# A change to a kernel

A Trainium2 kernel in raw Bass. Each change is traced through the code before it is run; then its result is given, and at the end why.

## The inputs

From the reference program:

~~~python
kernel_name = 'mk_sandwich_d1_jaxref_r4_1c79d3'
~~~

The reference program's inputs, by name, type and shape:

~~~text
L0_attn_hidden_states: float32 [4, 1024, 256]
L0_attn_Wq: float32 [256, 256]
L0_attn_Wk: float32 [256, 256]
L0_attn_fc1_w: float32 [16, 1]
L0_attn_fc1_b: float32 [16]
L0_attn_fc2_w: float32 [256, 16]
L0_attn_fc2_b: float32 [256]
L0_ffn_gate_w: float32 [256, 8]
L0_ffn_gate_b: float32 [8]
L0_ffn_w1: float32 [8, 256, 1024]
L0_ffn_b1: float32 [8, 1024]
L0_ffn_w2: float32 [8, 1024, 256]
L0_ffn_b2: float32 [8, 256]
~~~

## The kernel

This version passes the check below. Parts that the changes do not touch are left out, as marked.

~~~python
from contextlib import ExitStack
import numpy as np
import concourse.bass as bass
from concourse import mybir
F32 = mybir.dt.float32
F32R = mybir.dt.float32r
BF16 = mybir.dt.bfloat16
I32 = mybir.dt.int32
U32 = mybir.dt.uint32
ALU = mybir.AluOpType
ACT = mybir.ActivationFunctionType
AX_X = mybir.AxisListType.X
P = 128
EPS = 1e-5
RSQRT_MAGIC = float(0x5F3759DF)
MASKED = -1e30
B, L, D = 4, 1024, 256
NT = B * L
KC = D // P
TB = L // P
TT = NT // P
INNER = 16
HK = INNER + 1
HID = 64
NE, F = 8, 1024
FC = F // P
TM = 256
TPE = NT // TM
MAXG = 2 * NT // TM + NE
SG = 4
STEPS = TT // SG
PAIRS = STEPS // 2
REGION = NT + TM
XW = D + 4
ONE = 1
C_END, C_TILES, C_ROW = 0, NE, 2 * NE
TAB = MAXG + 2 * TPE + 1
C_ALL = C_ROW + TAB
BATCH_SENT = 2 * TB * 16
SENT_FIRST = TB
RSQRT_LINKS = 10
LN1_LINKS = 1 + RSQRT_LINKS
ROPE_LINKS = 3
HID_LINKS = 3
MID_LINKS = RSQRT_LINKS + 1 + 1 + RSQRT_LINKS
FIRST = 6
ROUTE_LINKS = 11
def hold(eng, sem, value, passed):
    eng.wait_ge(sem, value)
    eng.sem_inc(passed, 1)
class Chain:
    def __init__(self, eng, sem, done, links, passed=None):
        self.eng, self.sem, self.done, self.links, self.n, self.passed = eng, sem, done, links, 0, passed
# ... lines 54 to 59 left out
    def end(self):
        assert self.n == self.links, (self.n, self.links)
def rsqrt(ch, out, var, work):
    dve = ch.eng
    v, y, t = work
    ch(dve.tensor_scalar(v, var, EPS, None, ALU.add))
    ch(dve.tensor_scalar(y.bitcast(I32), v.bitcast(I32), -0.5, RSQRT_MAGIC, ALU.mult, ALU.add))
    ch(dve.tensor_tensor(t, y, y, ALU.mult))
    ch(dve.tensor_tensor(t, t, v, ALU.mult))
    ch(dve.tensor_scalar(out, t, 0.375, -1.25, ALU.mult, ALU.add))
    ch(dve.tensor_tensor(t, t, out, ALU.mult))
    ch(dve.scalar_tensor_tensor(out=y, in0=t, scalar=1.875, in1=y, op0=ALU.add, op1=ALU.mult))
    ch(dve.tensor_tensor(t, y, y, ALU.mult))
    ch(dve.scalar_tensor_tensor(out=t, in0=t, scalar=-0.5, in1=v, op0=ALU.mult, op1=ALU.mult))
    ch(dve.scalar_tensor_tensor(out=out, in0=t, scalar=1.5, in1=y, op0=ALU.add, op1=ALU.mult))
def build(nc, x_in, wqT, wkT, fc1_w, fc1_b, fc2_wT, fc2_b, low_rows, gate_w, gate_b, w1, b1T, w2, b2,
# ... lines 76 to 78 left out
    sorted_x = nc.dram_tensor("sorted_x", [NE * REGION, XW], F32).ap()
    sum_y = nc.dram_tensor("sum_y", [NT + TM, D], F32).ap()
    with ExitStack() as ctx:
        def sb(name, shape, dt, c=ctx):
            return c.enter_context(nc.sbuf_tensor(name, shape, dt))
        def sem(name, c=ctx):
            return c.enter_context(nc.semaphore(name))
        x_all = sb("x_all", [P, TT, D], F32)
        attn_shift = sb("attn_shift", [P, TT], F32)
        ident = sb("ident", [P, P], F32)
        b2_all = sb("b2_all", [P, NE, D], F32)
        b1_all = sb("b1_all", [P, NE, FC], F32)
# ... lines 91 to 99 left out
        xt = sb("xt", [P, TM // P, XW], F32)
# ... lines 101 to 105 left out
        passed = sem("passed")
# ... lines 107 to 120 left out
        def split_on_act(act, e, par, loads):
            if type(e) is not int or e > 0:
                act.wait_ge(b1_taken, e)
            act.wait_ge(weights_in[par], loads * 32)
            act.activation(w_hi[par][:, 0, :], w_stage[par][:, 0, :], ACT.Copy).then_inc(w_hi_ready[0], 1)
            act.activation(b1_now[par][:], b1_all[:, bass.ds(e, 1), :].rearrange("p e c -> p (e c)"),
                           ACT.Copy).then_inc(b1_taken, 1)
        def split_on_dve(dve, e, par, loads):
            dve.wait_ge(weights_in[par], loads * 32)
            dve.tensor_copy(w_hi[par][:, 1, :], w_stage[par][:, 1, :]).then_inc(w_hi_ready[1], 1)
            low_part(dve, e, par, 0)
        with ExitStack() as actx:
            def sa(name, shape, dt):
                return sb(name, shape, dt, actx)
            def pa(name, shape, dt):
                return actx.enter_context(nc.psum_tensor(name, shape, dt))
            def sm(name):
                return sem(name, actx)
# ... lines 139 to 146 left out
            fc1w = sa("fc1w", [P, INNER], F32)
            fc1b = sa("fc1b", [P, INNER], F32)
            fc2 = sa("fc2", [P, D], F32)
            fc2_hi = sa("fc2_hi", [P, D], F32R)
            fc2_parts = sa("fc2_parts", [P, D], F32R)
            lowrow = sa("lowrow", [P, 1], F32)
            gatew = sa("gatew", [P, KC, NE], F32)
            gateb = sa("gateb", [NE, 1], F32)
# ... lines 155 to 157 left out
            fill = sa("fill", [P, TM // P, XW], F32)
            fill_i = sa("fill_i", [P, TM // P], I32)
            stats = sa("stats", [P, TB, 6], F32)
            mv = sa("mv", [P, TB, 2], F32)
            rstd = sa("rstd", [P, TB], F32)
            shift = sa("shift", [P, TB], F32)
            nwork = sa("nwork", [P, 3, TB], F32)
            xn = sa("xn", [P, TB, D], F32)
            xT_hi = sa("xT_hi", [P, KC, L], F32R)
            xT_lo = sa("xT_lo", [P, KC, L], F32R)
# ... lines 168 to 171 left out
            probs = sa("probs", [P, L], BF16)
            osum = sa("osum", [P, TB], F32)
            hid16 = sa("hid16", [P, TB, INNER], F32)
            hid = sa("hid", [P, TB, HID], F32)
            hidT = sa("hidT", [P, TB // 2, P], F32R)
            mstats = sa("mstats", [P, TB, 6], F32)
            mmv = sa("mmv", [P, TB, 2], F32)
            mrstd = sa("mrstd", [P, 2, TB], F32)
            mshift = sa("mshift", [P, TB], F32)
            mwork = sa("mwork", [P, 3, TB], F32)
            x3T = sa("x3T", [P, KC, L], F32)
            wqk = x3T[:].rearrange("p k n -> p (k n)")[:, 0:KC * 2 * D].rearrange("p (k i d) -> p k i d", k=KC, i=2)
# ... lines 184 to 209 left out
            pWord = pP[0:1, 0, 0:P]
            pRank = pP[:, 1, 0:TB * NE]
            pTot = pP[:, 1, TB * NE:2 * TB * NE]
            x_first = [sm("x_first0"), sm("x_first1")]
            x_second = sm("x_second")
            x_rest = sm("x_rest")
            ident_in = sm("ident_in")
# ... lines 217 to 234 left out
            summed = sm("summed")
            mid_link = sm("mid_link")
            hid_link = sm("hid_link")
            attn_measured = sm("attn_measured")
            attn_aggregated = sm("attn_aggregated")
            hid_ready = sm("hid_ready")
            hid_turned = sm("hid_turned")
            hidT_ready = sm("hidT_ready")
# ... lines 243 to 267 left out
            CONSTS = 6 + 12
            with nc.Block() as block:
# ... lines 270 to 338 left out
                def _(act):
                    act.sem_inc(gexp_ready, ONE)
                    def norm_x(b):
                        act.wait_ge(xn_stats, b + 1)
                        act.wait_ge(xn_turned, b * 4)
                        for t in range(TB):
                            act.activation(xn[:, t, :], x_all[:, b * TB + t, :], ACT.Identity, bias=shift[:, t:t + 1],
                                           scale=rstd[:, t:t + 1]).then_inc(xn_ready, 1)
                    def turn_hi(b):
                        act.wait_ge(projected, b * 8)
                        for n in range(2 * KC):
# ... lines 350 to 360 left out
                    def sum_exps(b, tiles):
                        act.wait_ge(hid_ready, b + ONE)
                        for t in tiles:
                            act.wait_ge(scored, b * TB + t + 1)
                            act.wait_ge(summed, b * TB + t)
                            n = (t + 1) * P
                            act.activation(probs[:, 0:n],
                                           pS[:, 2 * (t % 2):2 * (t % 2) + 2, :].rearrange("p b n -> p (b n)")[:, 0:n],
                                           ACT.Exp, scale=1.0 / D ** 0.5,
                                           accum_out=osum[:, t:t + 1]).then_inc(summed, 1)
                    def take_hid(c):
                        act.wait_ge(hid_turned, c + 1 + ONE)
                        act.activation(hidT[:].rearrange("p g n -> p (g n)"), pT[:, 0, :],
                                       ACT.Copy).then_inc(hidT_ready, 1)
                    def norm_x3(c):
                        act.wait_ge(x3_stats, c + 1)
                        act.wait_ge(rows_left, c + ONE)
                        for h in range(2):
                            for t in range(4 * h, 4 * h + 4):
                                act.activation(xrow[:, t, 0:D], x_all[:, c * TB + t, :], ACT.Identity,
                                               bias=mshift[:, t:t + 1],
                                               scale=mrstd[:, 1, t:t + 1]).then_inc(x3_ready, 1)
                            for k in range(KC):
                                act.wait_ge(x3_turned, c * 4 + KC * h + k + 1)
                                act.activation(x3T[:, k, h * 512:(h + 1) * 512], pT[:, k, :],
# ... lines 386 to 396 left out
                    take_qk(0, 0)
                    act.wait_ge(consts_in, 16 * CONSTS)
                    split_on_act(act, 0, 0, 1)
                    sum_exps(0, range(TB))
                    with act.Fori(0, B - 1) as j:
                        take_hid(j)
                        norm_x(j + 1)
# ... lines 404 to 414 left out
                def _(pe):
# ... lines 416 to 426 left out
                            mm.then_inc(xn_turned, 1)
                    def project(b, routed):
                        pe.wait_ge(ranks_read, routed + ONE)
                        for n in range(8):
                            h, i, m = n // 4, (n // 2) % 2, n % 2
                            pe.wait_ge(xT_ready, b * 4 + 2 * (h + 1))
                            if n >= 2:
                                pe.wait_ge(qk_ready, b * 8 + n - 1)
                            tok = slice(h * 512, (h + 1) * 512)
                            mo = slice(m * P, (m + 1) * P)
                            for k in range(KC):
                                for w, x in ((wqk_lo, xT_hi), (wqk_hi, xT_hi), (wqk_hi, xT_lo)):
                                    mm = pe.matmul(pP[:, n % 2, :], w[:, k, i, mo], x[:, k, tok],
                                                   start=(k == 0 and w is wqk_lo), stop=(k == KC - 1 and x is xT_lo))
                            mm.then_inc(projected, 1)
                    def score(b, tiles):
                        pe.wait_ge(attn_added, b * TB)
                        for t in tiles:
                            if t == tiles[0]:
                                pe.wait_ge(roped, 2 * b + (1 if tiles[-1] < TB // 2 else 2))
                            if t >= 2:
                                pe.wait_ge(summed, b * TB + t - 1)
                            keys = (t + 1) * P
                            for a in range(0, keys, 512):
                                n = min(512, keys - a)
                                bank = pS[:, 2 * (t % 2) + a // 512, :]
                                last = a + n == keys
                                for m in range(KC):
                                    mm = pe.matmul(bank[:, 0:n], qkr[:, 0, m, t * P:(t + 1) * P],
                                                   qkr[:, 1, m, a:a + n], start=(m == 0), stop=(m == KC - 1 and not last))
                                if last:
                                    mm = pe.matmul(bank[:, n - P:n], identb[:], mask[:], start=False, stop=True)
                            mm.then_inc(scored, 1)
                    def attention_mlp(c):
                        pe.wait_ge(hid_ready, c + 1 + ONE)
                        for g in range(TB // 2):
                            mm = pe.transpose(pT[:, 0, g * P:(g + 1) * P],
                                              hid[:, 2 * g:2 * g + 2, :].rearrange("p t h -> p (t h)"), ident[:])
                        mm.then_inc(hid_turned, 1)
                        pe.wait_ge(hidT_ready, c + 1)
                        pe.wait_ge(summed, (c + 1) * TB)
                        for g in range(TB // 2):
                            for j in range(2):
                                rows = slice(HID * j, HID * j + 3 * HK)
                                mm = pe.matmul(pA[:, 4 * j + g, :], hidT[rows, g, :], fc2_parts[rows, :],
                                               start=True, stop=True)
                            if g % 2 == 1:
                                mm.then_inc(mlp_done, 1)
                    def gate(c, fronts):
                        for h in range(2):
                            for k in range(KC):
# ... lines 478 to 506 left out
                    project(0, 0)
                    pe.wait_ge(tables_in, 64)
                    pe.wait_ge(pool_set, 8)
                    pe.wait_ge(set_up, 8)
                    score(0, range(TB // 2))
                    score(0, range(TB // 2, TB))
                    with pe.Fori(0, B - 1) as j:
                        attention_mlp(j)
                        turn_x(j + 1)
                        project(j + 1, j)
# ... lines 517 to 526 left out
                def _(dve):
                    dve.sem_inc(hid_ready, ONE)
                    dve.sem_inc(ranks_read, ONE)
                    def measure_x(b, tiles=range(TB)):
                        for t in tiles:
                            s = dve.bn_stats(stats[:, t, :], x_all[:, b * TB + t, :])
                        if tiles[-1] == TB - 1:
                            s.then_inc(x_measured, 1)
                    def scale_x(b):
                        hold(dve, x_measured, b + 1, passed)
                        ch = Chain(dve, ln1_link, b, LN1_LINKS, passed)
                        for t in range(TB):
                            s = dve.bn_aggr(mv[:, t, :], stats[:, t, :])
                        ch(s)
                        dve.wait_ge(xn_ready, b * TB)
                        rsqrt(ch, rstd[:], mv[:, :, 1], [nwork[:, i, :] for i in range(3)])
                        dve.scalar_tensor_tensor(out=shift[:], in0=mv[:, :, 0], scalar=-1.0, in1=rstd[:],
                                                 op0=ALU.mult, op1=ALU.mult).then_inc(xn_stats, 1)
                        ch.end()
                    def turn_lo(b, pieces=range(2 * KC)):
                        for n in pieces:
                            h, k = n // KC, n % KC
                            dve.wait_ge(xT_hi_ready, b * 4 + n + 1)
                            tok = slice(h * 512, (h + 1) * 512)
                            dve.tensor_tensor(xT_lo[:, k, tok], pT[:, n % 2, :], xT_hi[:, k, tok].bitcast(F32),
                                              ALU.subtract).then_inc(xT_ready, 1)
                    def rope(call, b, taken, n0, n1):
                        dve.wait_ge(qk_ready, taken)
                        dve.wait_ge(scored, b * TB)
                        n = n1 - n0
                        co = cos_sb[:, n0:n1].rearrange("p (o n) -> p o n", o=1).to_broadcast([P, 2, n])
                        si = sin_sb[:, n0:n1].rearrange("p (o n) -> p o n", o=1).to_broadcast([P, 2, n])
                        ch = Chain(dve, rope_link, call, ROPE_LINKS)
                        for m, op in ((0, ALU.subtract), (1, ALU.add)):
                            dve.tensor_tensor(rope_a[:, :, 0:n], qk[:, :, m, n0:n1], co, ALU.mult)
                            ch(dve.tensor_tensor(rope_b[:, :, 0:n], qk[:, :, 1 - m, n0:n1], si, ALU.mult))
                            last = dve.tensor_tensor(qkr[:, :, m, n0:n1], rope_a[:, :, 0:n], rope_b[:, :, 0:n], op)
                            if m == 0:
                                ch(last)
                        ch.end()
                        last.then_inc(roped, 2 * n // L)
                    def hidden(c):
                        dve.wait_ge(summed, (c + 1) * TB)
                        dve.wait_ge(hid_turned, c + ONE)
                        ch = Chain(dve, hid_link, c, HID_LINKS)
                        ch(dve.tensor_tensor(hid16[:], osum[:].rearrange("p (t o) -> p t o", o=1).to_broadcast([P, TB, INNER]),
                                             fc1w[:].rearrange("p (o i) -> p o i", o=1).to_broadcast([P, TB, INNER]),
                                             ALU.mult))
                        ch(dve.tensor_tensor(hid16[:], hid16[:],
                                             fc1b[:].rearrange("p (o i) -> p o i", o=1).to_broadcast([P, TB, INNER]),
                                             ALU.add))
                        hi, lo, hi2 = (hid[:, :, HK * i:HK * i + INNER].bitcast(F32R) for i in range(3))
                        dve.tensor_scalar(hi2, hid16[:], 0.0, None, ALU.max)
                        ch(dve.tensor_scalar(hi, hid16[:], 0.0, None, ALU.max))
                        dve.scalar_tensor_tensor(out=lo, in0=hid16[:], scalar=0.0, in1=hi.bitcast(F32),
                                                 op0=ALU.max, op1=ALU.subtract).then_inc(hid_ready, 1)
                        ch.end()
                    def stats_attn(c):
                        for g in range(TB // 2):
                            if g % 2 == 0:
                                dve.wait_ge(mlp_done, c * (TB // 4) + g // 2 + 1)
                            for j in range(2):
                                s = dve.bn_stats(mstats[:, 2 * g + j, :], pA[:, 4 * j + g, :])
                        s.then_inc(attn_measured, 1)
                    def aggregate():
                        for t in range(TB):
                            s = dve.bn_aggr(mmv[:, t, :], mstats[:, t, :])
                        return s
                    def aggregate_attn(c):
                        hold(dve, attn_measured, c + 1, passed)
                        aggregate().then_inc(attn_aggregated, 1)
                    def mid(c):
                        work = [mwork[:, i, :] for i in range(3)]
                        ch = Chain(dve, mid_link, c, MID_LINKS, passed)
                        dve.wait_ge(attn_aggregated, c + 1)
                        rsqrt(ch, mrstd[:, 0, :], mmv[:, :, 1], work)
                        dve.scalar_tensor_tensor(out=attn_shift[:, bass.ds(c * TB, TB)], in0=mmv[:, :, 0], scalar=-1.0,
                                                 in1=mrstd[:, 0, :], op0=ALU.mult, op1=ALU.mult)
                        for t in range(TB):
                            xt = x_all[:, c * TB + t, :]
                            s = dve.scalar_tensor_tensor(out=xt, in0=pA[:, 4 * (t % 2) + t // 2, :],
                                                         scalar=mrstd[:, 0, t:t + 1], in1=xt,
                                                         op0=ALU.mult, op1=ALU.add).then_inc(attn_added, 1)
                        hold(dve, attn_added, (c + 1) * TB, passed)
                        for t in range(TB):
                            s = dve.bn_stats(mstats[:, t, :], x_all[:, c * TB + t, :])
                        ch(s, own=True)
                        ch(aggregate())
                        rsqrt(ch, mrstd[:, 1, :], mmv[:, :, 1], work)
                        dve.wait_ge(x3_ready, c * TB)
                        dve.scalar_tensor_tensor(out=mshift[:], in0=mmv[:, :, 0], scalar=-1.0, in1=mrstd[:, 1, :],
                                                 op0=ALU.mult, op1=ALU.mult).then_inc(x3_stats, 1)
                        ch.end()
                    def route(c):
                        ch = Chain(dve, route_link, c, ROUTE_LINKS, passed)
# ... lines 622 to 659 left out
                        dve.tensor_tensor(xrow[:, :, D + 3], gexp[:], xrow[:, :, D + 2],
                                          ALU.mult).then_inc(rows_ready, 1)
                        ch.end()
                    def steer_table():
                        n = [0]
                        def ch(ins):
                            n[0] += 1
                            ins.then_inc(steer_link, 1)
                            dve.wait_ge(steer_link, n[0])
                        end, count, tiles, incl, base, keep = (cnt[:, i, 0:NE] for i in range(6))
                        ch(dve.tensor_copy(end, carry[:, :, TB]))
                        dve.tensor_copy(steer[:, C_END:C_END + NE], end[0:1, :]).then_inc(ends_ready, 1)
                        done = gm[:, 4, :]
                        dve.tensor_scalar(done, carry[:, :, 0], -float(TM), None, ALU.add)
                        dve.memset(keep, 1.0)
                        ch(dve.scalar_tensor_tensor(out=count, in0=iota_e[:], scalar=-float(REGION), in1=end,
                                                    op0=ALU.mult, op1=ALU.add))
                        ch(dve.tensor_scalar(cnt_i[:, 0, :], count, float(TM - 1), None, ALU.add))
                        ch(dve.tensor_scalar(cnt_i[:, 1, :], cnt_i[:, 0, :], int(np.log2(TM)), None,
                                             ALU.arith_shift_right))
                        ch(dve.tensor_copy(tiles, cnt_i[:, 1, :]))
                        ch(dve.tensor_tensor_scan(incl, keep, tiles, 0.0, ALU.mult, ALU.add))
                        ch(dve.tensor_tensor(base, incl, tiles, ALU.subtract))
                        dve.scalar_tensor_tensor(out=steer[:, C_TILES:C_TILES + NE], in0=base[0:1, :], scalar=32.0,
                                                 in1=tiles[0:1, :], op0=ALU.mult, op1=ALU.add)
                        g = ids[:, 0:1]
                        mine, row, late, tmp = (gm[:, i, :] for i in range(4))
                        dve.tensor_scalar(mine, base, g, None, ALU.is_le)
                        ch(dve.tensor_scalar(tmp, base, g, None, ALU.subtract))
                        dve.scalar_tensor_tensor(out=mine, in0=incl, scalar=g, in1=mine, op0=ALU.is_gt, op1=ALU.mult)
                        ch(dve.tensor_scalar(tmp, tmp, -float(TM), None, ALU.mult))
                        ch(dve.scalar_tensor_tensor(out=row, in0=iota_e[:], scalar=float(REGION), in1=tmp,
                                                    op0=ALU.mult, op1=ALU.add))
                        ch(dve.tensor_tensor(late, row, done, ALU.is_gt))
                        ch(dve.scalar_tensor_tensor(out=row, in0=row, scalar=2.0, in1=late, op0=ALU.mult, op1=ALU.add))
                        ch(dve.tensor_tensor(row, row, mine, ALU.mult))
                        ch(dve.tensor_reduce(gcol[:, 0:2], gm[:, 0:2, :], AX_X, ALU.add))
                        dve.tensor_scalar(gcol[:, 2:3], gcol[:, 0:1], -1.0, 1.0, ALU.mult, ALU.add)
                        ch(dve.tensor_scalar(gcol[:, 3:4], end[:, 0:1], 2.0, 1.0, ALU.mult, ALU.add))
                        dve.scalar_tensor_tensor(out=gword[:], in0=gcol[:, 2:3], scalar=gcol[:, 3:4],
                                                 in1=gcol[:, 1:2], op0=ALU.mult, op1=ALU.add).then_inc(words_ready, 1)
                        dve.wait_ge(words_turned, 1)
                        dve.tensor_copy(steer[:, C_ROW:C_ROW + TAB], pWord[:, 0:TAB]).then_inc(steer_ready, 1)
# ... lines 703 to 712 left out
                    for i in range(0, 3, 2):
                        at = HK * i + INNER
                        dve.tensor_scalar(hid[:, :, at], hid[:, :, HID - 1], 1.0, None, ALU.add)
                    dve.tensor_copy(ids[:], ids_i[:])
                    dve.memset(scan_keep[:], 1.0)
                    dve.tensor_copy(iota_e[:], iota_i[:]).then_inc(set_up, 1)
                    dve.wait_ge(set_up, 3)
# ... lines 720 to 726 left out
                    dve.wait_ge(tables_in, 64)
                    rope(0, 0, 4, 0, L // 2)
                    dve.wait_ge(consts_in, 16 * CONSTS)
                    for j in range(2):
                        rows = slice(HID * j, HID * j + 3 * HK)
                        dve.tensor_copy(fc2_hi[rows, :], fc2[rows, :]).then_inc(set_up, 1)
                    dve.wait_ge(set_up, 6)
                    for j in range(2):
                        rows = slice(HID * j, HID * j + 3 * HK)
                        dve.scalar_tensor_tensor(out=fc2_parts[rows, :], in0=fc2_hi[rows, :].bitcast(F32),
                                                 scalar=lowrow[rows, 0:1], in1=fc2[rows, :],
                                                 op0=ALU.mult, op1=ALU.add).then_inc(set_up, 1)
                    rope(1, 0, 8, L // 2, L)
                    split_on_dve(dve, 0, 0, 1)
                    dve.wait_ge(x_rest, 16 * (B - 2))
                    def batch(j, more):
                        hidden(j)
                        if more:
                            measure_x(j + 2)
                        stats_attn(j)
                        turn_lo(j + 1, range(0, 2))
                        aggregate_attn(j)
                        turn_lo(j + 1, range(2, 4))
                        mid(j)
                        rope(j + 2, j + 1, (j + 2) * 8, 0, L)
                        if more:
                            scale_x(j + 2)
                        route(j)
                    with dve.Fori(0, B - 2) as j:
                        batch(j, True)
                    batch(B - 2, False)
                    hidden(B - 1)
                    stats_attn(B - 1)
                    aggregate_attn(B - 1)
                    mid(B - 1)
                    route(B - 1)
                    steer_table()
        y_sum = [sb(f"y_sum{s}", [P, SG, D], F32) for s in range(2)]
# ... lines 765 to 768 left out
        with ExitStack() as ectx:
            def se(name, shape, dt):
                return sb(name, shape, dt, ectx)
            def pe_sum(name, shape, dt):
                return ectx.enter_context(nc.psum_tensor(name, shape, dt))
            def sm(name):
                return sem(name, ectx)
# ... lines 776 to 807 left out
            TAG_LINKS = 4
# ... lines 809 to 881 left out
                    def turn_hi(g):
                        act.wait_ge(tile_turned, g + 1)
                        act.activation(xeT_hi[:], pX[:], ACT.Copy).then_inc(xeT_hi_ready, 1)
# ... lines 885 to 942 left out
                    def turn_lo(g):
                        dve.wait_ge(xeT_hi_ready, g + 1)
                        dve.tensor_tensor(xeT_lo[:], pX[:], xeT_hi[:].bitcast(F32), ALU.subtract).then_inc(xeT_ready, 1)
                        dve.wait_ge(tile_in, 16 * (g + 1))
                        dve.tensor_copy(tag[:], xt[:, :, D:XW]).then_inc(tag_saved, 1)
# ... lines 948 to 982 left out
        with ExitStack() as octx:
            def so(name, shape, dt):
                return sb(name, shape, dt, octx)
            def sm(name):
                return sem(name, octx)
# ... lines 988 to 998 left out
            last_normed = sm("last_normed")
            last_ready = sm("last_ready")
            stored = sm("stored")
            OUT_LINKS = 3 + RSQRT_LINKS
            out_tiles = out_rows.rearrange("(t p) d -> p t d", p=P)
            def residual(eng, s, normed, count, done):
                eng.wait_ge(normed, count)
                eng.tensor_tensor(z[s][:], z[s][:], x_all[:, s * SG:(s + 1) * SG, :], ALU.add).then_inc(done, 1)
            with nc.Block() as block:
# ... lines 1008 to 1019 left out
                def _(dve):
                    for v in range(PAIRS):
# ... lines 1022 to 1029 left out
                            last = dve.bn_aggr(fmv[:, t, :], fstats[:, t, :])
                        ch(last)
                        rsqrt(ch, frstd[:, two], fmv[:, :, 1], [fwork[:, i, :] for i in range(3)])
                        ch(dve.scalar_tensor_tensor(out=fshift[:, two], in0=fmv[:, :, 0], scalar=-1.0,
                                                    in1=frstd[:, two], op0=ALU.mult, op1=ALU.mult))
                        ch.end()
                        dve.tensor_tensor(fshift[:, two], fshift[:, two], attn_shift[:, two], ALU.add).then_inc(out_stats, 1)
                    s = STEPS - 1
                    dve.wait_ge(out_stats, PAIRS)
                    for t in range(SG):
# ... lines 1040 to 1055 left out
                def _(pool):
                    for s in range(STEPS - 1):
                        residual(pool, s, out_normed, s + 1, out_ready)
def low_rows():
    at = np.arange(P) % HID // HK
# ... lines 1061 to 1064 left out
    row, col = np.arange(P)[:, None], np.arange(P)[None, :]
# ... lines 1066 to 1072 left out
def kernel(**inputs):
# ... lines 1074 to 1095 left out
    args = [nc.dram_tensor(k, v.shape, mybir.dt.from_np(v.dtype), kind="ExternalInput").ap() for k, v in arrays.items()]
    args.append(nc.dram_tensor("out", [B, L, D], F32, kind="ExternalOutput").ap())
# ... lines 1098 to 1101 left out
~~~

## The check

Each version is built for the chip and then run in the instruction-level simulator with its race detector on. The run must end, and the outputs must be finite and agree with the reference within bounds. A version can fail by a data race, a semaphore race, a deadlock, NaN or inf, wrong values, a read of memory that it has not written, or a refusal by the build. The simulator fills memory that was never written with NaN and refuses most reads of bytes that still belong to an earlier tile. The race detector takes semaphore waits and drains, with what follows from them, as order. Queue order serves between TensorE's matmuls and transposes, except in the row-tile case below; on another engine it does not order a compute instruction's write after an earlier compute instruction's read, whatever the distance. It also counts as data races, when nothing orders them, two engines on one PSUM bank and 32-partition quadrant, reads included; two matmuls from different row tiles of one tiling mode into one bank and quadrant; and two Pool instructions in which different Q7 cores both read or both write the same 16 partitions, the cores being counted from each operand's start partition. A wait on an engine's compute instruction covers its earlier compute instructions. Most reads of SBUF or PSUM bytes last written under another tensor's name are refused, padding included.

## Change 1, to the kernel above

~~~diff
--- before.py
+++ after.py
@@ -21,6 +21,7 @@
 TT = NT // P
 INNER = 16
 HK = INNER + 1
+HQ = INNER + 2
 HID = 64
 NE, F = 8, 1024
 FC = F // P
@@ -42,7 +43,7 @@
 LN1_LINKS = 1 + RSQRT_LINKS
 ROPE_LINKS = 3
 HID_LINKS = 3
-MID_LINKS = RSQRT_LINKS + 1 + 1 + RSQRT_LINKS
+MID_LINKS = 2 + RSQRT_LINKS + 1 + 1 + RSQRT_LINKS
 FIRST = 6
 ROUTE_LINKS = 11
 def hold(eng, sem, value, passed):
@@ -62,7 +63,7 @@
 def rsqrt(ch, out, var, work):
     dve = ch.eng
     v, y, t = work
-    ch(dve.tensor_scalar(v, var, EPS, None, ALU.add))
+    ch(dve.tensor_scalar(v, var, 0.0, EPS, ALU.max, ALU.add))
     ch(dve.tensor_scalar(y.bitcast(I32), v.bitcast(I32), -0.5, RSQRT_MAGIC, ALU.mult, ALU.add))
     ch(dve.tensor_tensor(t, y, y, ALU.mult))
     ch(dve.tensor_tensor(t, t, v, ALU.mult))
@@ -84,7 +85,6 @@
         def sem(name, c=ctx):
             return c.enter_context(nc.semaphore(name))
         x_all = sb("x_all", [P, TT, D], F32)
-        attn_shift = sb("attn_shift", [P, TT], F32)
         ident = sb("ident", [P, P], F32)
         b2_all = sb("b2_all", [P, NE, D], F32)
         b1_all = sb("b1_all", [P, NE, FC], F32)
@@ -147,7 +147,14 @@
             fc1w = sa("fc1w", [P, INNER], F32)
             fc1b = sa("fc1b", [P, INNER], F32)
             fc2 = sa("fc2", [P, D], F32)
+            fc2_stats = sa("fc2_stats", [P, 6], F32)
+            fc2_mv = sa("fc2_mv", [P, 2], F32)
+            fc2c = sa("fc2c", [P, D], F32)
             fc2_hi = sa("fc2_hi", [P, D], F32R)
+            fc2T = sa("fc2T", [P, KC, 3 * HK], F32)
+            gram = sa("gram", [P, HQ], F32)
+            gram_hi = sa("gram_hi", [P, HQ], F32R)
+            gram_parts = sa("gram_parts", [P, HQ], F32R)
             fc2_parts = sa("fc2_parts", [P, D], F32R)
             lowrow = sa("lowrow", [P, 1], F32)
             gatew = sa("gatew", [P, KC, NE], F32)
@@ -158,10 +165,10 @@
             fill = sa("fill", [P, TM // P, XW], F32)
             fill_i = sa("fill_i", [P, TM // P], I32)
             stats = sa("stats", [P, TB, 6], F32)
-            mv = sa("mv", [P, TB, 2], F32)
-            rstd = sa("rstd", [P, TB], F32)
-            shift = sa("shift", [P, TB], F32)
-            nwork = sa("nwork", [P, 3, TB], F32)
+            mv = sa("mv", [P, 2 * TB, 2], F32)
+            rstd = sa("rstd", [P, 2 * TB], F32)
+            shift = sa("shift", [P, 2 * TB], F32)
+            nwork = sa("nwork", [P, 3, 2 * TB], F32)
             xn = sa("xn", [P, TB, D], F32)
             xT_hi = sa("xT_hi", [P, KC, L], F32R)
             xT_lo = sa("xT_lo", [P, KC, L], F32R)
@@ -172,12 +179,13 @@
             probs = sa("probs", [P, L], BF16)
             osum = sa("osum", [P, TB], F32)
             hid16 = sa("hid16", [P, TB, INNER], F32)
+            hid1 = sa("hid1", [P, TB, HK], F32)
             hid = sa("hid", [P, TB, HID], F32)
             hidT = sa("hidT", [P, TB // 2, P], F32R)
             mstats = sa("mstats", [P, TB, 6], F32)
-            mmv = sa("mmv", [P, TB, 2], F32)
-            mrstd = sa("mrstd", [P, 2, TB], F32)
-            mshift = sa("mshift", [P, TB], F32)
+            quad = sa("quad", [P, TB, HK], F32)
+            attn_var = sa("attn_var", [P, TB], F32)
+            attn_rstd = sa("attn_rstd", [P, TB], F32)
             mwork = sa("mwork", [P, 3, TB], F32)
             x3T = sa("x3T", [P, KC, L], F32)
             wqk = x3T[:].rearrange("p k n -> p (k n)")[:, 0:KC * 2 * D].rearrange("p (k i d) -> p k i d", k=KC, i=2)
@@ -210,6 +218,9 @@
             pWord = pP[0:1, 0, 0:P]
             pRank = pP[:, 1, 0:TB * NE]
             pTot = pP[:, 1, TB * NE:2 * TB * NE]
+            pQuad = pP[:, 1, 256:256 + TB * HQ]
+            pFc2T = pT[:, 0, 0:KC * 3 * HK]
+            pGram = pT[:, 1, 0:HQ]
             x_first = [sm("x_first0"), sm("x_first1")]
             x_second = sm("x_second")
             x_rest = sm("x_rest")
@@ -235,8 +246,14 @@
             summed = sm("summed")
             mid_link = sm("mid_link")
             hid_link = sm("hid_link")
-            attn_measured = sm("attn_measured")
-            attn_aggregated = sm("attn_aggregated")
+            fc2_link = sm("fc2_link")
+            fc2_ready = sm("fc2_ready")
+            fc2_turned = sm("fc2_turned")
+            fc2T_ready = sm("fc2T_ready")
+            gram_done = sm("gram_done")
+            gram_ready = sm("gram_ready")
+            quad_done = sm("quad_done")
+            quad_read = sm("quad_read")
             hid_ready = sm("hid_ready")
             hid_turned = sm("hid_turned")
             hidT_ready = sm("hidT_ready")
@@ -342,8 +359,9 @@
                         act.wait_ge(xn_stats, b + 1)
                         act.wait_ge(xn_turned, b * 4)
                         for t in range(TB):
-                            act.activation(xn[:, t, :], x_all[:, b * TB + t, :], ACT.Identity, bias=shift[:, t:t + 1],
-                                           scale=rstd[:, t:t + 1]).then_inc(xn_ready, 1)
+                            act.activation(xn[:, t, :], x_all[:, b * TB + t, :], ACT.Identity,
+                                           bias=shift[:, TB + t:TB + t + 1],
+                                           scale=rstd[:, TB + t:TB + t + 1]).then_inc(xn_ready, 1)
                     def turn_hi(b):
                         act.wait_ge(projected, b * 8)
                         for n in range(2 * KC):
@@ -378,8 +396,8 @@
                         for h in range(2):
                             for t in range(4 * h, 4 * h + 4):
                                 act.activation(xrow[:, t, 0:D], x_all[:, c * TB + t, :], ACT.Identity,
-                                               bias=mshift[:, t:t + 1],
-                                               scale=mrstd[:, 1, t:t + 1]).then_inc(x3_ready, 1)
+                                               bias=shift[:, t:t + 1],
+                                               scale=rstd[:, t:t + 1]).then_inc(x3_ready, 1)
                             for k in range(KC):
                                 act.wait_ge(x3_turned, c * 4 + KC * h + k + 1)
                                 act.activation(x3T[:, k, h * 512:(h + 1) * 512], pT[:, k, :],
@@ -397,7 +415,10 @@
                     take_qk(0, 0)
                     act.wait_ge(consts_in, 16 * CONSTS)
                     split_on_act(act, 0, 0, 1)
-                    sum_exps(0, range(TB))
+                    sum_exps(0, range(TB // 2))
+                    act.wait_ge(fc2_turned, 1)
+                    act.activation(fc2T[:].rearrange("p k r -> p (k r)"), pFc2T, ACT.Copy).then_inc(fc2T_ready, 1)
+                    sum_exps(0, range(TB // 2, TB))
                     with act.Fori(0, B - 1) as j:
                         take_hid(j)
                         norm_x(j + 1)
@@ -427,6 +448,7 @@
                             mm.then_inc(xn_turned, 1)
                     def project(b, routed):
                         pe.wait_ge(ranks_read, routed + ONE)
+                        pe.wait_ge(quad_read, routed + ONE + (0 if type(b) is int and b == 0 else 1))
                         for n in range(8):
                             h, i, m = n // 4, (n // 2) % 2, n % 2
                             pe.wait_ge(xT_ready, b * 4 + 2 * (h + 1))
@@ -459,19 +481,40 @@
                             mm.then_inc(scored, 1)
                     def attention_mlp(c):
                         pe.wait_ge(hid_ready, c + 1 + ONE)
+                        if type(c) is not int:
+                            pe.wait_ge(gram_ready, 2 * 4)
                         for g in range(TB // 2):
                             mm = pe.transpose(pT[:, 0, g * P:(g + 1) * P],
                                               hid[:, 2 * g:2 * g + 2, :].rearrange("p t h -> p (t h)"), ident[:])
                         mm.then_inc(hid_turned, 1)
                         pe.wait_ge(hidT_ready, c + 1)
+                        for g in range(TB // 2):
+                            for j in range(2):
+                                rows = slice(HID * j, HID * j + 3 * HK)
+                                at = (2 * g + j) * HQ
+                                mm = pe.matmul(pQuad[:, at:at + HQ], hidT[rows, g, :], gram_parts[rows, :],
+                                               start=True, stop=True)
+                        mm.then_inc(quad_done, 1)
                         pe.wait_ge(summed, (c + 1) * TB)
                         for g in range(TB // 2):
                             for j in range(2):
                                 rows = slice(HID * j, HID * j + 3 * HK)
                                 mm = pe.matmul(pA[:, 4 * j + g, :], hidT[rows, g, :], fc2_parts[rows, :],
                                                start=True, stop=True)
-                            if g % 2 == 1:
-                                mm.then_inc(mlp_done, 1)
+                        mm.then_inc(mlp_done, 1)
+                    def turn_fc2():
+                        pe.wait_ge(fc2_ready, 2)
+                        for k in range(KC):
+                            mm = pe.transpose(pFc2T[:, k * 3 * HK:(k + 1) * 3 * HK], fc2c[0:3 * HK, k * P:(k + 1) * P],
+                                              ident[0:3 * HK, 0:3 * HK])
+                        mm.then_inc(fc2_turned, 1)
+                    def square_fc2():
+                        pe.wait_ge(fc2T_ready, 1)
+                        for j in range(2):
+                            for k in range(KC):
+                                mm = pe.matmul(pGram[HID * j:HID * j + 3 * HK, :], fc2T[:, k, :], fc2T[:, k, 0:HQ],
+                                               start=(k == 0), stop=(k == KC - 1))
+                        mm.then_inc(gram_done, 1)
                     def gate(c, fronts):
                         for h in range(2):
                             for k in range(KC):
@@ -507,9 +550,11 @@
                     project(0, 0)
                     pe.wait_ge(tables_in, 64)
                     pe.wait_ge(pool_set, 8)
-                    pe.wait_ge(set_up, 8)
+                    pe.wait_ge(set_up, 4)
                     score(0, range(TB // 2))
+                    turn_fc2()
                     score(0, range(TB // 2, TB))
+                    square_fc2()
                     with pe.Fori(0, B - 1) as j:
                         attention_mlp(j)
                         turn_x(j + 1)
@@ -527,20 +572,24 @@
                 def _(dve):
                     dve.sem_inc(hid_ready, ONE)
                     dve.sem_inc(ranks_read, ONE)
+                    dve.sem_inc(quad_read, ONE)
                     def measure_x(b, tiles=range(TB)):
                         for t in tiles:
                             s = dve.bn_stats(stats[:, t, :], x_all[:, b * TB + t, :])
                         if tiles[-1] == TB - 1:
                             s.then_inc(x_measured, 1)
+                    def aggregate_x():
+                        for t in range(TB):
+                            s = dve.bn_aggr(mv[:, TB + t, :], stats[:, t, :])
+                        return s
                     def scale_x(b):
                         hold(dve, x_measured, b + 1, passed)
                         ch = Chain(dve, ln1_link, b, LN1_LINKS, passed)
-                        for t in range(TB):
-                            s = dve.bn_aggr(mv[:, t, :], stats[:, t, :])
-                        ch(s)
+                        ch(aggregate_x())
                         dve.wait_ge(xn_ready, b * TB)
-                        rsqrt(ch, rstd[:], mv[:, :, 1], [nwork[:, i, :] for i in range(3)])
-                        dve.scalar_tensor_tensor(out=shift[:], in0=mv[:, :, 0], scalar=-1.0, in1=rstd[:],
+                        at = slice(TB, 2 * TB)
+                        rsqrt(ch, rstd[:, at], mv[:, at, 1], [nwork[:, i, at] for i in range(3)])
+                        dve.scalar_tensor_tensor(out=shift[:, at], in0=mv[:, at, 0], scalar=-1.0, in1=rstd[:, at],
                                                  op0=ALU.mult, op1=ALU.mult).then_inc(xn_stats, 1)
                         ch.end()
                     def turn_lo(b, pieces=range(2 * KC)):
@@ -578,44 +627,44 @@
                         hi, lo, hi2 = (hid[:, :, HK * i:HK * i + INNER].bitcast(F32R) for i in range(3))
                         dve.tensor_scalar(hi2, hid16[:], 0.0, None, ALU.max)
                         ch(dve.tensor_scalar(hi, hid16[:], 0.0, None, ALU.max))
+                        dve.tensor_scalar(hid1[:, :, 0:INNER], hid16[:], 0.0, None, ALU.max)
                         dve.scalar_tensor_tensor(out=lo, in0=hid16[:], scalar=0.0, in1=hi.bitcast(F32),
                                                  op0=ALU.max, op1=ALU.subtract).then_inc(hid_ready, 1)
                         ch.end()
-                    def stats_attn(c):
-                        for g in range(TB // 2):
-                            if g % 2 == 0:
-                                dve.wait_ge(mlp_done, c * (TB // 4) + g // 2 + 1)
-                            for j in range(2):
-                                s = dve.bn_stats(mstats[:, 2 * g + j, :], pA[:, 4 * j + g, :])
-                        s.then_inc(attn_measured, 1)
-                    def aggregate():
-                        for t in range(TB):
-                            s = dve.bn_aggr(mmv[:, t, :], mstats[:, t, :])
-                        return s
-                    def aggregate_attn(c):
-                        hold(dve, attn_measured, c + 1, passed)
-                        aggregate().then_inc(attn_aggregated, 1)
-                    def mid(c):
-                        work = [mwork[:, i, :] for i in range(3)]
+                    def mid(c, more):
                         ch = Chain(dve, mid_link, c, MID_LINKS, passed)
-                        dve.wait_ge(attn_aggregated, c + 1)
-                        rsqrt(ch, mrstd[:, 0, :], mmv[:, :, 1], work)
-                        dve.scalar_tensor_tensor(out=attn_shift[:, bass.ds(c * TB, TB)], in0=mmv[:, :, 0], scalar=-1.0,
-                                                 in1=mrstd[:, 0, :], op0=ALU.mult, op1=ALU.mult)
+                        dve.wait_ge(hid_ready, c + 1 + ONE)
+                        hold(dve, quad_done, c + 1, passed)
+                        ch(dve.tensor_tensor(quad[:], pQuad.rearrange("p (t k) -> p t k", k=HQ)[:, :, 0:HK], hid1[:], ALU.mult))
+                        dve.sem_inc(quad_read, 1)
+                        ch(dve.tensor_reduce(attn_var[:], quad[:], AX_X, ALU.add))
+                        rsqrt(ch, attn_rstd[:], attn_var[:], [mwork[:, i, :] for i in range(3)])
+                        hold(dve, mlp_done, c + 1, passed)
                         for t in range(TB):
                             xt = x_all[:, c * TB + t, :]
                             s = dve.scalar_tensor_tensor(out=xt, in0=pA[:, 4 * (t % 2) + t // 2, :],
-                                                         scalar=mrstd[:, 0, t:t + 1], in1=xt,
+                                                         scalar=attn_rstd[:, t:t + 1], in1=xt,
                                                          op0=ALU.mult, op1=ALU.add).then_inc(attn_added, 1)
                         hold(dve, attn_added, (c + 1) * TB, passed)
                         for t in range(TB):
                             s = dve.bn_stats(mstats[:, t, :], x_all[:, c * TB + t, :])
                         ch(s, own=True)
-                        ch(aggregate())
-                        rsqrt(ch, mrstd[:, 1, :], mmv[:, :, 1], work)
+                        for t in range(TB):
+                            s = dve.bn_aggr(mv[:, t, :], mstats[:, t, :])
+                        if more:
+                            hold(dve, x_measured, c + 3, passed)
+                            s = aggregate_x()
+                        ch(s)
                         dve.wait_ge(x3_ready, c * TB)
-                        dve.scalar_tensor_tensor(out=mshift[:], in0=mmv[:, :, 0], scalar=-1.0, in1=mrstd[:, 1, :],
-                                                 op0=ALU.mult, op1=ALU.mult).then_inc(x3_stats, 1)
+                        if more:
+                            dve.wait_ge(xn_ready, (c + 2) * TB)
+                        n = 2 * TB if more else TB
+                        rsqrt(ch, rstd[:, 0:n], mv[:, 0:n, 1], [nwork[:, i, 0:n] for i in range(3)])
+                        dve.scalar_tensor_tensor(out=shift[:, 0:TB], in0=mv[:, 0:TB, 0], scalar=-1.0,
+                                                 in1=rstd[:, 0:TB], op0=ALU.mult, op1=ALU.mult).then_inc(x3_stats, 1)
+                        if more:
+                            dve.scalar_tensor_tensor(out=shift[:, TB:n], in0=mv[:, TB:n, 0], scalar=-1.0,
+                                                     in1=rstd[:, TB:n], op0=ALU.mult, op1=ALU.mult).then_inc(xn_stats, 1)
                         ch.end()
                     def route(c):
                         ch = Chain(dve, route_link, c, ROUTE_LINKS, passed)
@@ -660,6 +709,30 @@
                         dve.tensor_tensor(xrow[:, :, D + 3], gexp[:], xrow[:, :, D + 2],
                                           ALU.mult).then_inc(rows_ready, 1)
                         ch.end()
+                    def center_fc2():
+                        for j in range(2):
+                            rows = slice(HID * j, HID * j + 3 * HK)
+                            dve.bn_stats(fc2_stats[rows, :], fc2[rows, :]).then_inc(fc2_link, 1)
+                            dve.wait_ge(fc2_link, 2 * j + 1)
+                            dve.bn_aggr(fc2_mv[rows, :], fc2_stats[rows, :]).then_inc(fc2_link, 1)
+                            dve.wait_ge(fc2_link, 2 * j + 2)
+                            dve.tensor_scalar(fc2c[rows, :], fc2[rows, :], fc2_mv[rows, 0:1], None,
+                                              ALU.subtract).then_inc(fc2_ready, 1)
+                    def halve_fc2():
+                        dve.wait_ge(gram_done, 1)
+                        for j in range(2):
+                            rows = slice(HID * j, HID * j + 3 * HK)
+                            dve.tensor_scalar(gram[rows, :], pGram[rows, :], 1.0 / D, None, ALU.mult).then_inc(gram_ready, 1)
+                            dve.tensor_copy(fc2_hi[rows, :], fc2c[rows, :]).then_inc(fc2_link, 1)
+                            dve.wait_ge(gram_ready, 4 * j + 1)
+                            dve.tensor_copy(gram_hi[rows, :], gram[rows, :]).then_inc(gram_ready, 1)
+                            dve.wait_ge(gram_ready, 4 * j + 2)
+                            dve.wait_ge(fc2_link, 4 + j + 1)
+                            for hi, full, parts in ((gram_hi, gram, gram_parts), (fc2_hi, fc2c, fc2_parts)):
+                                dve.scalar_tensor_tensor(out=parts[rows, :], in0=hi[rows, :].bitcast(F32),
+                                                         scalar=lowrow[rows, 0:1], in1=full[rows, :],
+                                                         op0=ALU.mult, op1=ALU.add).then_inc(gram_ready, 1)
+                            dve.wait_ge(gram_ready, 4 * j + 4)
                     def steer_table():
                         n = [0]
                         def ch(ins):
@@ -713,6 +786,7 @@
                     for i in range(0, 3, 2):
                         at = HK * i + INNER
                         dve.tensor_scalar(hid[:, :, at], hid[:, :, HID - 1], 1.0, None, ALU.add)
+                    dve.memset(hid1[:, :, INNER:HK], 1.0)
                     dve.tensor_copy(ids[:], ids_i[:])
                     dve.memset(scan_keep[:], 1.0)
                     dve.tensor_copy(iota_e[:], iota_i[:]).then_inc(set_up, 1)
@@ -727,38 +801,24 @@
                     dve.wait_ge(tables_in, 64)
                     rope(0, 0, 4, 0, L // 2)
                     dve.wait_ge(consts_in, 16 * CONSTS)
-                    for j in range(2):
-                        rows = slice(HID * j, HID * j + 3 * HK)
-                        dve.tensor_copy(fc2_hi[rows, :], fc2[rows, :]).then_inc(set_up, 1)
-                    dve.wait_ge(set_up, 6)
-                    for j in range(2):
-                        rows = slice(HID * j, HID * j + 3 * HK)
-                        dve.scalar_tensor_tensor(out=fc2_parts[rows, :], in0=fc2_hi[rows, :].bitcast(F32),
-                                                 scalar=lowrow[rows, 0:1], in1=fc2[rows, :],
-                                                 op0=ALU.mult, op1=ALU.add).then_inc(set_up, 1)
+                    center_fc2()
                     rope(1, 0, 8, L // 2, L)
                     split_on_dve(dve, 0, 0, 1)
+                    halve_fc2()
                     dve.wait_ge(x_rest, 16 * (B - 2))
                     def batch(j, more):
                         hidden(j)
                         if more:
                             measure_x(j + 2)
-                        stats_attn(j)
-                        turn_lo(j + 1, range(0, 2))
-                        aggregate_attn(j)
-                        turn_lo(j + 1, range(2, 4))
-                        mid(j)
+                        turn_lo(j + 1)
+                        mid(j, more)
                         rope(j + 2, j + 1, (j + 2) * 8, 0, L)
-                        if more:
-                            scale_x(j + 2)
                         route(j)
                     with dve.Fori(0, B - 2) as j:
                         batch(j, True)
                     batch(B - 2, False)
                     hidden(B - 1)
-                    stats_attn(B - 1)
-                    aggregate_attn(B - 1)
-                    mid(B - 1)
+                    mid(B - 1, False)
                     route(B - 1)
                     steer_table()
         y_sum = [sb(f"y_sum{s}", [P, SG, D], F32) for s in range(2)]
@@ -999,7 +1059,7 @@
             last_normed = sm("last_normed")
             last_ready = sm("last_ready")
             stored = sm("stored")
-            OUT_LINKS = 3 + RSQRT_LINKS
+            OUT_LINKS = 2 + RSQRT_LINKS
             out_tiles = out_rows.rearrange("(t p) d -> p t d", p=P)
             def residual(eng, s, normed, count, done):
                 eng.wait_ge(normed, count)
@@ -1030,10 +1090,9 @@
                             last = dve.bn_aggr(fmv[:, t, :], fstats[:, t, :])
                         ch(last)
                         rsqrt(ch, frstd[:, two], fmv[:, :, 1], [fwork[:, i, :] for i in range(3)])
-                        ch(dve.scalar_tensor_tensor(out=fshift[:, two], in0=fmv[:, :, 0], scalar=-1.0,
-                                                    in1=frstd[:, two], op0=ALU.mult, op1=ALU.mult))
+                        dve.scalar_tensor_tensor(out=fshift[:, two], in0=fmv[:, :, 0], scalar=-1.0,
+                                                 in1=frstd[:, two], op0=ALU.mult, op1=ALU.mult).then_inc(out_stats, 1)
                         ch.end()
-                        dve.tensor_tensor(fshift[:, two], fshift[:, two], attn_shift[:, two], ALU.add).then_inc(out_stats, 1)
                     s = STEPS - 1
                     dve.wait_ge(out_stats, PAIRS)
                     for t in range(SG):
~~~

### Trace

1. Hunks in order, no judgement.
- Constants: `HQ` = 18 and `MID_LINKS` + 2; `rsqrt` clamps `var` with max before adding `EPS`.
- `attn_shift` is removed.
- New SBUF: `fc2_stats`, `fc2_mv`, `fc2c`, `fc2T`, `gram`, `gram_hi`, `gram_parts`, `hid1`, `quad`, `attn_var`, `attn_rstd`. `mv`, `rstd`, `shift`, `nwork` double; `mmv`, `mrstd`, `mshift` go.
- New PSUM views: `pQuad` in `pP` bank 1, `pFc2T` in `pT` index 0, `pGram` in `pT` index 1.
- Semaphores: `attn_measured` and `attn_aggregated` are replaced by eight others.
- ACT: `norm_x` and `norm_x3` use the halves of `shift` and `rstd`; `sum_exps(0)` is split around a copy to `fc2T`.
- PE: `project` waits on `quad_read`; `attention_mlp` gains quad matmuls and one `mlp_done`; `turn_fc2` and `square_fc2` are new; the `set_up` wait drops to 4.
- DVE: `aggregate_x`, `hid1`, a new `mid`, `center_fc2`, `halve_fc2`; the batch order changes.
- Output: `OUT_LINKS` falls to 2 + 10, and the `attn_shift` addition goes.

2. Link counts. `mid` calls `ch` for quad and reduce (2), `rsqrt` (10), bn_stats (1), aggregate (1), `rsqrt` (10): 24, equal to `2 + RSQRT_LINKS + 1 + 1 + RSQRT_LINKS`. `hidden` still makes 3. In `scale_x`, 1 + 10 equals `LN1_LINKS`. The body of `Chain.__call__` is left out. The counts close.

3. Does the setup deadlock? DVE runs `rope(0)`, `center_fc2`, `rope(1)`, the split, then `halve_fc2`. PE runs the first half of score, `turn_fc2` (`fc2_ready` 2), the second half, `square_fc2`. ACT sums tiles 0 to 3, waits for `fc2_turned` 1, copies, and sums tiles 4 to 7. PE score t=4 needs `summed` 3, which the first half supplies. `gram_done` comes after `fc2T_ready`, and DVE waits for it only after `rope(1)`, which score needs. No cycle appears.

4. The counts in `halve_fc2`. `fc2_link` leaves `center_fc2` at 4. For j=0, `gram_ready` goes 1, 2, then 4, with `fc2_link` 5. For j=1 it goes 5, 6, then 8, with `fc2_link` 6. The waits `4 * j + 1`, `4 * j + 2`, `4 + j + 1` and `4 * j + 4` match. PE's `pe.wait_ge(gram_ready, 2 * 4)` is met.

5. `set_up` 4 instead of 8: the old wait for 6 stood after two copies, so the count was 4 before them, and the four removed increments make up the difference. The protection of `fc2_parts` moves to `gram_ready` 8, tested in the Fori body before the first use. The last `attention_mlp`, with an int argument, follows it on PE.

6. Is `pT` free for `turn_fc2`? `project(0, 0)` waits for `xT_ready` 4, so DVE has finished `turn_lo(0)`, and each of those pieces waited for `xT_hi_ready` from ACT. The write to `pFc2T` is ordered. ACT's read ends at `fc2T_ready`, before `square_fc2`. DVE's `pGram` reads precede `gram_ready` 8, before the next `pT` transposes. Closed.

7. Operands of `pGram`: the outputs lie at partitions 0:51 and 64:115, with K = 128 from `fc2T[:, k, :]`. These are different column tiles in different quadrants, which the Trainium skill's page on PSUM allows in one bank. `start` at k=0 for j=1 clears only has_written bits, not data, and the j=0 group is already complete, so the j=0 sums survive. Closed.

8. `pQuad` against other users of `pP` bank 1. Columns 256 to 399 are disjoint from `pRank` and `pTot`, but the bank is shared. For c=0, `hid_ready` follows `rope(1, 0, 8, ...)`, hence `qk_ready` 8: ACT has read the projections. For c=1, `hidden(1)` comes after `route(0)` and `rope(2, 1, 16, ...)`. In the other direction `project(j + 1, j)` needs `quad_read` ≥ j + 2, reached when `mid(j)` increments it after its quad read. For j=0 that is 2; for j=2 it is 4. Cross-engine order closes, with the body of `rank` unseen.

9. Do the quad matmuls conflict among themselves? The loop is:
`rows = slice(HID * j, HID * j + 3 * HK)`, `at = (2 * g + j) * HQ`, `pe.matmul(pQuad[:, at:at + HQ], hidT[rows, g, :], gram_parts[rows, :], start=True, stop=True)`.
First trip g=0, j=0: rows 0:51, columns 256:274 of bank 1. Next g=0, j=1: rows 64:115, columns 274:292 of the same bank. Middle trip g=2: rows 0:51 at 328:346 and rows 64:115 at 346:364. Last g=3, j=1: rows 64:115 at 382:400. Every output covers all 128 partitions, so all four quadrants.

10. The row tile follows the operand's start partition. K = 51 fits a 64-row tile, at row 0 for j=0 and row 64 for j=1, both with 128 columns: two row tiles of one tiling mode. Could issue order on PE serve? The Trainium skill's PSUM page says different row tiles cannot access one bank at once and that software must synchronise them, with a collision even at disjoint columns. The check says the same: queue order serves between TensorE's matmuls and transposes, "except in the row-tile case below". No wait stands between the j=0 and j=1 matmuls; only the last increments `quad_done`.

11. Comparison with the value product: `pA[:, 4 * j + g, :]`, with D = 256 floats, is 1 KiB per index, two to a bank. j=0 uses indices 0 to 3 (banks 0, 1) and j=1 uses 4 to 7 (banks 2, 3). That layout keeps the row tiles in separate banks; `pQuad` interleaves them in one. The suspicion stands.

12. Remaining places. `hid1` is written before the `hid_ready` increment, and its ones column in setup. `quad`'s `in0` is the only PSUM tensor input. For j=0, `x_measured` 3 is met after `measure_x(2)`, and `xn_ready` 16 after `norm_x(1)`; `xn_stats` reaches 3 for `norm_x(2)`. `x3_ready` guards the rewrite of the lower `shift` and `rstd`. With centred `fc2c`, the attention mean is zero, so dropping `attn_shift` is consistent. SBUF growth is a few KiB and the total cannot be formed.

13. Weighing: the row-tile conflict of steps 9 and 10 occurs at the first `attention_mlp`, on every schedule, since nothing orders the pair. No earlier build or setup fault was found. The forecast is a data race reported on `pP` bank 1 between quad matmuls at rows 0 and 64.

Verdict before the run: it fails with a data race (chance of passing: 5 in 100).

### Result

The version failed with a data race.

~~~text
PsumBankConflict: PSUM bank conflict (core 0): PE WRITE(pP) and the earlier PE WRITE(pP) both use PSUM bank 3, partitions 0-31, and nothing orders them: the earlier instruction is PE instruction #107 and engine PE is only synchronized with PE instructions through #106. PSUM collision: two Tensor Engine matmuls from different row tiles (stationary operands at SBUF partitions 0 and 64, tiling mode 64x128) write the same PSUM bank quadrant (partitions 0-127 and 0-127) without ordering. The PE array runs different row tiles of one tiling mode concurrently; on trn2 this is NRT error 1004 (PSUM_COLLISION) at 4 or more fp32 columns per matmul and silently wrong sums at 1-2 columns.
Prior Instruction I-829 :  PE Matmult wait:S[hidT_ready]>=R[PE_tmp_826] out=[dt.float32@pP_set+768:[[1024, 128], [1, 18]]] in=[dt.float32r@gram_parts_set:[[18, 51], [1, 18]], dt.float32r@hidT_set:[[512, 51], [1, 128]]] start_tensor_calc=True stop_tensor_calc=True tile_size=(64, 128) tile_position=(0, 0) 
Current Instruction I-830 :  PE Matmult out=[dt.float32@pP_set+786:[[1024, 128], [1, 18]]] in=[dt.float32r@gram_parts_set+1152:[[18, 51], [1, 18]], dt.float32r@hidT_set+32768:[[512, 51], [1, 128]]] start_tensor_calc=True stop_tensor_calc=True tile_size=(64, 128) tile_position=(64, 0) 
~~~

## Trying a fix

Steps 9 and 10 already found it. I-829 and I-830 are the g=0 quad matmuls at `pP` offsets 768 and 786, columns 256 and 274 of bank 1, row tiles 0 and 64, unordered. A wait on j=0's completion must precede j=1.

~~~diff
--- before.py
+++ after.py
@@ -489,11 +489,13 @@
                         mm.then_inc(hid_turned, 1)
                         pe.wait_ge(hidT_ready, c + 1)
-                        for g in range(TB // 2):
-                            for j in range(2):
-                                rows = slice(HID * j, HID * j + 3 * HK)
+                        for j in range(2):
+                            rows = slice(HID * j, HID * j + 3 * HK)
+                            if j == 1:
+                                pe.wait_ge(quad_done, c * 2 + 1)
+                            for g in range(TB // 2):
                                 at = (2 * g + j) * HQ
                                 mm = pe.matmul(pQuad[:, at:at + HQ], hidT[rows, g, :], gram_parts[rows, :],
                                                start=True, stop=True)
-                        mm.then_inc(quad_done, 1)
+                            mm.then_inc(quad_done, 1)
                         pe.wait_ge(summed, (c + 1) * TB)
                         for g in range(TB // 2):
@@ -635,5 +637,5 @@
                         ch = Chain(dve, mid_link, c, MID_LINKS, passed)
                         dve.wait_ge(hid_ready, c + 1 + ONE)
-                        hold(dve, quad_done, c + 1, passed)
+                        hold(dve, quad_done, (c + 1) * 2, passed)
                         ch(dve.tensor_tensor(quad[:], pQuad.rearrange("p (t k) -> p t k", k=HQ)[:, :, 0:HK], hid1[:], ALU.mult))
                         dve.sem_inc(quad_read, 1)
~~~

All four row-0 products finish before the first row-64 product starts, so the pair is ordered. `quad_done` rises by 2 per batch: PE waits for 2c + 1, DVE for 2c + 2, and the next batch's increments follow DVE's `hid_ready`. No space or semaphore is added. The value product already separates its row tiles by bank. The main risk is a fault that the early stop hid, in `mid`, its unseen `Chain` waits, or the numerics of the quadratic form. Chance of passing: 70 in 100.

The patched version passed the check.

The pass confirms in the simulator that the wait between the j=0 and j=1 products orders the row tiles, and that the doubled `quad_done` counts hold; the patched version was not run on a chip. The patch cures the fault and gives up the overlap of the two row tiles. "must precede j=1" is too strong: a separate PSUM bank for each j, as in `pA`, would also keep the row tiles apart. Whether the other bank of `pP` is free for this rests partly on lines left out.

## Why change 1 failed

The deciding rule comes from the Trainium skill's PSUM page and from the message: queue order does not keep different row tiles of one tiling mode off one bank and quadrant. In the printed lines before the change, only the `pA` products used these row tiles, and their bank layout kept them apart. The fault is real on the chip: each matmul writes 18 fp32 columns, and the page gives error 1004 at four or more. The failing version was not run on a chip.

The trace in hindsight. Steps 9 and 10 decided it, and step 11 gave the contrast with `pA`. The words "with a collision even at disjoint columns" in step 10 follow from the page's rule for row tiles, which goes by bank and quadrant and not by column; the message reports the conflict for disjoint outputs. Steps 2 and 8 rest partly on the unseen bodies of `__call__` and `rank`. The pass of the patched version supports the remaining setup and semaphore counts in the simulator.

To carry over. When added matmuls take their operands from different start partitions with K small enough for row tiles, check that no two row tiles of one tiling mode write one PSUM bank and quadrant unless a wait or an explicit drain separates them; disjoint columns and issue order on TensorE are not enough.
